# A change to a kernel

A Trainium2 kernel in raw Bass. Each change is traced through the code before it is run; then its result is given, and at the end why.

## The inputs

The reference program's inputs, by name, type and shape:

~~~text
x: float32 [32, 512, 512]
ctx_1024: float32 [32, 77, 512]
L0_xattn_Wq: float32 [512, 1024]
L0_xattn_bq: float32 [1024]
L0_xattn_Wk: float32 [512, 1024]
L0_xattn_bk: float32 [1024]
L0_xattn_Wv: float32 [512, 1024]
L0_xattn_bv: float32 [1024]
L0_xattn_Wo: float32 [1024, 512]
L0_xattn_bo: float32 [512]
L0_xattn_ln_gamma: float32 [512]
L0_xattn_ln_beta: float32 [512]
~~~

## The kernel

This version passes the check below. Parts that the changes do not touch are left out, as marked.

~~~python
from contextlib import ExitStack
import concourse.bass as bass
from concourse import mybir
F32 = mybir.dt.float32
F32R = mybir.dt.float32r
ALU = mybir.AluOpType
ACT = mybir.ActivationFunctionType
AX_X = mybir.AxisListType.X
P = 128
EPS = 1e-5
def three_passes(nc, out, stationary, moving, first, last):
    (s_hi, s_lo), (m_hi, m_lo) = stationary, moving
# ... lines 13 to 17 left out
def build_kernel(nc, x, ctx_in, wq, bq, wk, bk, wv, bv, wo, bo, gamma, beta, out):
    B, S, D = x.shape
    KEYS = ctx_in.shape[1]
    H = wq.shape[1]
    DH = 64
    PAIRS = H // P
    DC = D // P
    QT = S // P
# ... lines 26 to 30 left out
    RT = GROUP // P
    HALF = H // 2
    W2 = 2 * KEYS
    K_SCALE = float(DH) ** -0.5
    assert K_SCALE == 0.125 and D == 512 and S == 512 and H == 1024
# ... lines 36 to 38 left out
    with ExitStack() as whole:
        def sem(name):
            return whole.enter_context(nc.semaphore(name))
        def sb(stack, name, shape, dt=F32):
            return stack.enter_context(nc.sbuf_tensor(name, shape, dt))
        banks = [whole.enter_context(nc.psum_tensor(f"bank{i}", [P, 512], F32)) for i in range(8)]
        wq_s = sb(whole, "wq_s", [P, 2, DC, H], F32R)
        wo_s = sb(whole, "wo_s", [P, 2, PAIRS, D], F32R)
        ident = sb(whole, "ident", [P, P])
        gam = sb(whole, "gam", [P, DC])
        bet = sb(whole, "bet", [P, DC])
# ... lines 50 to 57 stand in the diff
    HALF = g["HALF"]
    wq_s, wo_s, ident, gam, bet, bq_c, minus_half, eps_c = (
        g["wq_s"], g["wo_s"], g["ident"], g["gam"], g["bet"], g["bq_c"], g["minus_half"], g["eps_c"])
    wq, wk, wv, wo, bq, bk, bv = g["wq"], g["wk"], g["wv"], g["wo"], g["bq"], g["bk"], g["bv"]
    k_dram, v_dram, ctx_rows = g["k_dram"], g["v_dram"], g["ctx_rows"]
    with ExitStack() as st:
        wk_s = sb(st, "wk_s", [P, 2, DC, H], F32R)
        wv_s = sb(st, "wv_s", [P, 2, DC, H], F32R)
        w_raw = sb(st, "w_raw", [P, 2, H])
        c_n = sb(st, "c_n", [P, RT, D])
        c_T = sb(st, "c_T", [P, 2, DC, P])
        c_s = sb(st, "c_s", [P, 2, DC, GROUP], F32R)
# ... lines 70 to 74 left out
        stats = sb(st, "c_stats", [P, RT, 6])
        mv = sb(st, "c_mv", [P, RT, 2])
        counts = sb(st, "c_counts", [P, 1])
        var_eps = sb(st, "c_var_eps", [P, RT])
        rstd = sb(st, "c_rstd", [P, RT])
        ps_k = [banks[0], banks[1]]
        ps_v = [[banks[2], banks[3]], [banks[4], banks[5]]]
        ps_t = [banks[6], banks[7]]
# ... lines 83 to 106 left out
        chunks = [(w.rearrange("(c p) n -> c p n", p=P)[c], [ws[:, i, c, :] for i in range(2)])
                  for w, ws in ((wk, wk_s), (wv, wv_s), (wq, wq_s)) for c in range(DC)]
        chunks += [(wo.rearrange("(c a p) n -> c p a n", p=P, a=2)[c],
                    [wo_s[:, i, 2 * c:2 * c + 2, :] for i in range(2)]) for c in range(PAIRS // 2)]
        EARLY = 2 * DC
        block = st.enter_context(nc.Block())
        @block.sync
        def _(sp):
            def load_context(row, t):
                sp.dma_start(c_n[:, t, :], ctx_rows[bass.ds(row, P), :]).then_inc(ctx_loaded[t], 16)
            def load_weight(n):
                if n >= 2:
                    sp.wait_ge(w_split, n - 1)
                dst = w_raw[:, n % 2, :]
                if n >= 3 * DC:
                    dst = dst.rearrange("p (a n) -> p a n", a=2)
                sp.dma_start(dst, chunks[n][0]).then_inc(w_loaded[n % 2], 16)
# ... lines 124 to 135 stand in the diff
                if not last:
                    next_rows = [offset(sp, r * STEP + STEP + t * P) for t in range(RT)]
                    for t in range(RT):
                        sp.wait_ge(c_transposed, RT * r + t + 1)
                        load_context(next_rows[t], t)
                if first:
                    for n in range(EARLY, len(chunks)):
                        load_weight(n)
# ... lines 144 to 149 stand in the diff
        @block.gpsimd
        def _(pool):
            pool.memset(ident[:, :], 0.0).then_inc(consts_made, 1)
            pool.memset(minus_half[:, :], -0.5).then_inc(consts_made, 1)
            pool.memset(eps_c[:, :], EPS).then_inc(consts_made, 1)
            pool.wait_ge(consts_made, 3)
            pool.affine_select(out=ident[:, :], in_=ident[:, :], compare_op=ALU.not_equal, fill=1.0, base=0,
                               pattern=[[-1, P]], channel_multiplier=1).then_inc(consts_made, 1)
            def rstd_of(r):
                pool.wait_ge(c_aggregated, RT * (r + 1))
                pool.tensor_tensor(var_eps[:, :], mv[:, :, 1], eps_c[:, 0:RT], ALU.add).then_inc(c_var_eps, 1)
                pool.wait_ge(c_var_eps, r + 1)
                pool.tensor_tensor(rstd[:, :], var_eps[:, :], minus_half[:, 0:RT], ALU.pow).then_inc(c_rstd_done, 1)
# ... lines 163 to 168 stand in the diff
                for t in range(RT):
                    dve.wait_ge(ctx_loaded[t], 16 * (r + 1))
                    nc.vector.bn_stats(stats[:, t, :], c_n[:, t, :]).then_inc(c_stats_done, 1)
                dve.wait_ge(c_stats_done, RT * (r + 1))
                nc.vector.tensor_copy(counts[:, :], stats[:, RT - 1, 0:1]).then_inc(c_counted, 1)
                for t in range(RT):
                    nc.vector.bn_aggr(mv[:, t, :], stats[:, t, :]).then_inc(c_aggregated, 1)
            def normalise(r):
                for t in range(RT):
                    dve.wait_ge(c_rstd_done, r + 1)
                    nc.vector.tensor_scalar(c_n[:, t, :], c_n[:, t, :], mv[:, t, 0:1], rstd[:, t:t + 1],
                                            ALU.subtract, ALU.mult).then_inc(c_normed, 1)
            def split_weight(n):
                raw = w_raw[:, n % 2, :]
                if n >= 3 * DC:
                    raw = raw.rearrange("p (a n) -> p a n", a=2)
                hi, lo = chunks[n][1]
# ... lines 186 to 188 left out
                nc.vector.tensor_tensor(lo, raw, hi.bitcast(F32), ALU.subtract).then_inc(w_split, 1)
            def split_context(r, t):
                cols = slice(t * P, (t + 1) * P)
                dve.wait_ge(cT_ready, (RT * r + t + 1) * DC)
                nc.vector.tensor_copy(c_s[:, 0, :, cols], c_T[:, t % 2]).then_inc(c_rounded, 1)
                dve.wait_ge(c_rounded, RT * r + t + 1)
                nc.vector.tensor_tensor(c_s[:, 1, :, cols], c_T[:, t % 2], c_s[:, 0, :, cols].bitcast(F32),
                                        ALU.subtract).then_inc(c_split, 1)
# ... lines 197 to 204 stand in the diff
                split_weight(2 + t)
            for n in range(2 + RT, EARLY):
# ... lines 207 to 218 stand in the diff
                        if t >= 2:
                            dve.wait_ge(v_stored[t % 2], 16 * ((RT // 2) * r + 1))
                        elif not first:
                            dve.wait_ge(v_stored[t % 2], 16 * (RT // 2) * r)
                        nc.vector.tensor_tensor(v_st[:, t % 2, n * HALF:(n + 1) * HALF], ps_v[t % 2][n][:, :],
# ... lines 224 to 229 stand in the diff
            group(GROUPS - 1, False, True)
        @block.scalar
        def _(act):
            def evacuate_transposed(r, t):
                act.wait_ge(c_transposed, RT * r + t + 1)
                for c in range(DC):
                    if c == 0:
                        if t >= 2:
                            act.wait_ge(c_split, RT * r + t - 1)
                        elif type(r) is not int or r > 0:
                            act.wait_ge(c_split, RT * r + t - 1)
                    nc.scalar.activation(c_T[:, t % 2, c, :], ps_t[t % 2][:, c * P:(c + 1) * P], ACT.Identity,
                                         bias=bet[:, c:c + 1], scale=gam[:, c:c + 1]).then_inc(cT_ready, 1)
# ... lines 243 to 246 left out
            def group(r, first, last):
                rows = [offset(act, r * STEP + t * P) for t in range(RT)]
                for m in range(PAIRS):
# ... lines 250 to 254 left out
                    nc.scalar.activation(k_st[:, m % 2, :], ps_k[m % 2][:, :], ACT.Identity,
                                         bias=bk_8[:, m:m + 1], scale=K_SCALE).then_inc(k_ready, 1)
# ... lines 257 to 270 left out
        def _(pe):
            def transpose_tile(r, t, start):
# ... lines 273 to 275 left out
                for c in range(DC):
                    last = nc.tensor.transpose(ps_t[t % 2][:, c * P:(c + 1) * P], c_n[:, t, c * P:(c + 1) * P],
# ... lines 278 to 282 left out
            def group(r, first, last):
                pe.wait_ge(c_split, RT * (r + 1))
                for m in range(PAIRS):
# ... lines 286 to 288 left out
                    for c in range(DC):
                        if first and m == 0:
                            pe.wait_ge(w_split, c + 1)
                        mm = three_passes(nc, ps_k[m % 2][:, :], (wk_s[:, 0, c, cols], wk_s[:, 1, c, cols]),
                                          (c_s[:, 0, c, :], c_s[:, 1, c, :]), c == 0, c == DC - 1)
                    mm.then_inc(k_projected, 1)
                for t in range(RT):
                    rows = slice(t * P, (t + 1) * P)
                    for n in range(2):
# ... lines 298 to 300 left out
                        for c in range(DC):
                            if first and t == 0 and n == 0:
                                pe.wait_ge(w_split, DC + c + 1)
                            mm = three_passes(nc, ps_v[t % 2][n][:, :], (c_s[:, 0, c, rows], c_s[:, 1, c, rows]),
                                              (wv_s[:, 0, c, cols], wv_s[:, 1, c, cols]), c == 0, c == DC - 1)
# ... lines 306 to 311 stand in the diff
            group(GROUPS - 1, False, True)
def attend(nc, sem, sb, banks, g):
    B, S, D, KEYS, H = g["B"], g["S"], g["D"], g["KEYS"], g["H"]
    DH, PAIRS, DC, QT, W2 = g["DH"], g["PAIRS"], g["DC"], g["QT"], g["W2"]
# ... lines 316 to 329 stand in the diff
        k_s = sb(st, "k_s", [P, 2, PAIRS, W2], F32R)
        v_in = sb(st, "v_in", [KEYS, PAIRS, 2, DH])
        v_s = sb(st, "v_s", [KEYS, 2, PAIRS, PV], F32R)
        prob = sb(st, "prob", [P, 2, QT, 2, KEYS])
        pT_s = sb(st, "pT_s", [KEYS, 2, 2, 2, S], F32R)
        o_s = sb(st, "o_s", [P, 2, PAIRS, S], F32R)
        o_out = sb(st, "o_out", [P, 2, D])
        bo_b = sb(st, "bo_b", [P, D])
# ... lines 338 to 371 stand in the diff
        vb_split = sem("vb_split")
        q_projected = sem("q_projected")
        q_hi = sem("q_hi")
        q_lo = sem("q_lo")
# ... lines 376 to 383 left out
        o_ready = sem("o_ready")
        o_hi = sem("o_hi")
        o_lo = sem("o_lo")
# ... lines 387 to 393 stand in the diff
        def _(sp):
            def load_x(row, dst, loaded):
                sp.dma_start(dst[:, :, :], x_rows[bass.ds(row, S), :].rearrange("(t p) d -> p t d", p=P)).then_inc(loaded, 16)
            def load_k(key):
                sp.dma_start(k_in[:, :, :], k_dram[:, :, bass.ds(key, KEYS)].rearrange("m p c -> p m c")).then_inc(k_loaded, 16)
            def load_v(key):
                sp.dma_start(v_in[:, :, :, :], v_dram[bass.ds(key, KEYS), :].rearrange("k (m a d) -> k m a d", m=PAIRS, a=2)).then_inc(v_loaded, 16)
            def store_out(b, rows):
# ... lines 402 to 408 stand in the diff
            load_x(0, x_bo, x_reloaded)
            def batch(b, first, last):
                if not last:
                    next_row, next_key = offset(sp, b * S + S), offset(sp, b * KEYS + KEYS)
                if not first:
# ... lines 414 to 420 stand in the diff
                    sp.wait_ge(vb_split, b + 1)
                    load_v(next_key)
                if not first:
                    store_out(b - 1, out_row)
                    load_x(row, x_bo, x_reloaded)
            batch(0, True, False)
            with sp.Fori(1, B - 1) as b:
                batch(b, False, False)
            batch(B - 1, False, True)
            store_out(B - 1, [(B - 1) * S + t * P for t in range(QT)])
            for s in range(2):
                sp.wait_ge(out_stored[s], 16 * (QT // 2) * B)
        @block.gpsimd
        def _(pool):
# ... lines 435 to 445 stand in the diff
                    pool.tensor_tensor(x_bo[:, t, :], x_bo[:, t, :], bo_b[:, :], ALU.add).then_inc(residual_ready, 1)
            def values_low(b):
                pool.wait_ge(vb_rounded, b + 1)
                pool.tensor_tensor(v_halves[1], v_in[:, :, :, :], v_halves[0].bitcast(F32), ALU.subtract).then_inc(vb_split, 1)
            def divide(b, p):
                for h in range(2):
                    pr = prob[:, p % 2, 2 * h:2 * h + 2].rearrange("p t a k -> p (t a) k")
# ... lines 453 to 508 stand in the diff
                    dve.wait_ge(scores_ready, 2 * PAIRS * b)
                for a in range(2):
                    rows, cols = slice(a * DH, (a + 1) * DH), slice(a * KEYS, (a + 1) * KEYS)
                    nc.vector.tensor_copy(k_s[rows, 0, :, cols], k_in[rows]).then_inc(kb_rounded, 1)
                for a in range(2):
                    rows, cols = slice(a * DH, (a + 1) * DH), slice(a * KEYS, (a + 1) * KEYS)
                    dve.wait_ge(kb_rounded, 2 * b + a + 1)
                    nc.vector.tensor_tensor(k_s[rows, 1, :, cols], k_in[rows], k_s[rows, 0, :, cols].bitcast(F32),
                                            ALU.subtract).then_inc(kb_split, 1)
            def query_low(b, p):
                j = PAIRS * b + p
                dve.wait_ge(q_hi, j + 1)
                nc.vector.scalar_tensor_tensor(out=q_s[:, p % 2, 1, :], in0=ps_proj[Q_BANK[p]][:, :],
                                               scalar=bq_c[:, p:p + 1], in1=q_s[:, p % 2, 0, :].bitcast(F32),
                                               op0=ALU.add, op1=ALU.subtract).then_inc(q_lo, 1)
            def maxima(b, p):
                for h in range(2):
                    dve.wait_ge(scores_ready, 2 * (PAIRS * b + p) + h + 1)
                    nc.vector.tensor_reduce(neg_max[:, p % 2, 2 * h:2 * h + 2, :].rearrange("p t a -> p (t a)"),
                                            ps_s[h][:, 0:2 * W2].rearrange("p (t k) -> p t k", k=KEYS),
                                            AX_X, ALU.max, negate=True).then_inc(max_ready, 1)
            def reciprocals(b, p):
                for h in range(2):
                    dve.wait_ge(exp_ready, 2 * (PAIRS * b + p) + h + 1)
                    nc.vector.reciprocal(recip[:, p % 2, 2 * h:2 * h + 2, :], sums[:, p % 2, 2 * h:2 * h + 2, :]).then_inc(recip_ready, 1)
            def probs_low(b, p):
                for a in range(2):
                    dve.wait_ge(pT_hi, 2 * (PAIRS * b + p) + a + 1)
                    nc.vector.tensor_tensor(pT_s[:, p % 2, a, 1, :], ps_pT[a][0:KEYS, :],
                                            pT_s[:, p % 2, a, 0, :].bitcast(F32), ALU.subtract).then_inc(pT_lo, 1)
            def output_low(b, p):
# ... lines 540 to 615 stand in the diff
                if not (first and p < 2):
                    act.wait_ge(scores_ready, 2 * j - 2)
                nc.scalar.activation(q_s[:, p % 2, 0, :], ps_proj[Q_BANK[p]][:, :], ACT.Identity,
                                     bias=bq_c[:, p:p + 1]).then_inc(q_hi, 1)
            def exponentials(b, p, first):
                j = PAIRS * b + p
                if not (first and p < 2):
                    act.wait_ge(probs_transposed, 2 * j - 2)
                for h in range(2):
                    act.wait_ge(max_ready, 2 * j + h + 1)
                    for n in range(4):
                        t, a = 2 * h + n // 2, n % 2
                        last = nc.scalar.activation(prob[:, p % 2, t, a, :], ps_s[h][:, n * KEYS:(n + 1) * KEYS], ACT.Exp,
                                                    bias=neg_max[:, p % 2, t, a:a + 1],
                                                    accum_out=sums[:, p % 2, t, a:a + 1])
                    last.then_inc(exp_ready, 1)
            def probs_high(b, p, first):
                j = PAIRS * b + p
                for a in range(2):
                    act.wait_ge(probs_transposed, 2 * j + a + 1)
# ... lines 636 to 705 stand in the diff
            def score(b, p, n, first):
                j = PAIRS * b + p
                t, way = n // 3, n % 3
                h = t // 2
                if n == 0:
                    pe.wait_ge(q_lo, j + 1)
# ... lines 712 to 716 left out
                mm = nc.tensor.matmul(ps_s[h][:, (t % 2) * W2:(t % 2 + 1) * W2], q_s[:, p % 2, q_part, t * P:(t + 1) * P],
                                      k_s[:, k_part, p, :], start=way == 0, stop=way == 2)
                if n % 6 == 5:
                    mm.then_inc(scores_ready, 1)
            def transpose_prob(b, p, n, first):
# ... lines 722 to 727 left out
                mm = nc.tensor.transpose(ps_pT[a][0:KEYS, t * P:(t + 1) * P], prob[:, p % 2, t, a, :], ident[:, :])
                if t == QT - 1:
                    mm.then_inc(probs_transposed, 1)
            def scores(b, p, first):
                for n in range(3 * QT):
                    score(b, p, n, first)
            def transpose_probs(b, p, first):
                for n in range(2 * QT):
                    transpose_prob(b, p, n, first)
            def scores_and_transposes(b, p, b2, p2, first):
                ahead = QT
                for n in range(3 * QT):
                    score(b, p, n, first)
                    if n >= ahead:
                        transpose_prob(b2, p2, n - ahead, first)
            def weigh_values(b, p, first):
# ... lines 744 to 748 left out
                for a in range(2):
                    pe.wait_ge(pT_lo, 2 * j + a + 1)
                    cols = slice(a * DH, a * DH + P)
                    mm = three_passes(nc, ps_o[p % 2][:, :], (v_s[:, 0, p, cols], v_s[:, 1, p, cols]),
                                      (pT_s[:, p % 2, a, 0, :], pT_s[:, p % 2, a, 1, :]), a == 0, a == 1)
                mm.then_inc(o_ready, 1)
            def project_output(b, is_last):
                for t in range(QT):
                    if t == 0:
                        pe.wait_ge(o_lo, PAIRS * (b + 1))
                    if t < 2:
                        if not is_last:
                            pe.wait_ge(q_lo, PAIRS * (b + 1) + 2 + t)
                    else:
                        pe.wait_ge(out_ready, QT * b + t - 1)
                    rows = slice(t * P, (t + 1) * P)
                    for p in range(PAIRS):
# ... lines 766 to 803 stand in the diff
            project_output(B - 1, True)
def kernel(**inputs):
# ... lines 806 to 826 left out
~~~

## The check

Each version is built for the chip and then run in the instruction-level simulator with its race detector on. The run must end, and the outputs must be finite and agree with the reference within bounds. A version can fail by a data race, a semaphore race, a deadlock, NaN or inf, wrong values, a read of memory that it has not written, or a refusal by the build. The simulator fills memory that was never written with NaN and refuses most reads of bytes that still belong to an earlier tile.

## Change 1, to the kernel above

~~~diff
--- before.py
+++ after.py
@@ -50,8 +50,45 @@
         bq_c = sb(whole, "bq_c", [P, PAIRS])
         minus_half = sb(whole, "minus_half", [P, 4])
         eps_c = sb(whole, "eps_c", [P, 4])
+        x_in = sb(whole, "x_in", [P, QT, D])
+        x_n = sb(whole, "x_n", [P, QT, D])
+        x_stats = sb(whole, "x_stats", [P, QT, 6])
+        x_counts = sb(whole, "x_counts", [P, 1])
+        x_mv = sb(whole, "x_mv", [P, QT, 2])
+        x_var = sb(whole, "x_var", [P, QT])
+        x_rstd = sb(whole, "x_rstd", [P, QT])
+        x_loaded = sem("x_loaded")
+        x_stats_done = sem("x_stats_done")
+        x_counted = sem("x_counted")
+        x_aggregated = sem("x_aggregated")
+        x_var_eps = sem("x_var_eps")
+        x_rstd_done = sem("x_rstd_done")
+        x_normed = sem("x_normed")
+        x_transposed = sem("x_transposed")
+        xT_ready = sem("xT_ready")
         project_context(nc, sem, sb, banks, locals())
         attend(nc, sem, sb, banks, locals())
+def x_statistics(nc, dve, g, b):
+    for t in range(g["QT"]):
+        dve.wait_ge(g["x_loaded"], 16 * (b + 1))
+        nc.vector.bn_stats(g["x_stats"][:, t, :], g["x_in"][:, t, :]).then_inc(g["x_stats_done"], 1)
+def x_aggregate(nc, dve, g, b):
+    QT = g["QT"]
+    dve.wait_ge(g["x_stats_done"], QT * (b + 1))
+    nc.vector.tensor_copy(g["x_counts"][:, :], g["x_stats"][:, QT - 1, 0:1]).then_inc(g["x_counted"], 1)
+    for t in range(QT):
+        nc.vector.bn_aggr(g["x_mv"][:, t, :], g["x_stats"][:, t, :]).then_inc(g["x_aggregated"], 1)
+def x_inverse_deviation(nc, pool, g, b):
+    QT = g["QT"]
+    pool.wait_ge(g["x_aggregated"], QT * (b + 1))
+    pool.tensor_tensor(g["x_var"][:, :], g["x_mv"][:, :, 1], g["eps_c"][:, 0:QT], ALU.add).then_inc(g["x_var_eps"], 1)
+    pool.wait_ge(g["x_var_eps"], b + 1)
+    pool.tensor_tensor(g["x_rstd"][:, :], g["x_var"][:, :], g["minus_half"][:, 0:QT], ALU.pow).then_inc(g["x_rstd_done"], 1)
+def x_normalise(nc, dve, g, b):
+    for t in range(g["QT"]):
+        dve.wait_ge(g["x_rstd_done"], b + 1)
+        nc.vector.tensor_scalar(g["x_n"][:, t, :], g["x_in"][:, t, :], g["x_mv"][:, t, 0:1], g["x_rstd"][:, t:t + 1],
+                                ALU.subtract, ALU.mult).then_inc(g["x_normed"], 1)
 def project_context(nc, sem, sb, banks, g):
     B, D, H, PAIRS, DC, ROWS = g["B"], g["D"], g["H"], g["PAIRS"], g["DC"], g["ROWS"]
     GROUP, GROUPS, STEP, RT, K_SCALE = g["GROUP"], g["GROUPS"], g["STEP"], g["RT"], g["K_SCALE"]
@@ -124,12 +161,9 @@
             load_context(0, 0)
             for dst, src in ((gam, g["gamma"]), (bet, g["beta"]), (bq_c, bq), (bk_c, bk)):
                 sp.dma_start(dst[:, :], src).then_inc(consts_loaded, 16)
-            load_weight(0)
-            load_context(P, 1)
-            load_weight(1)
-            for t in range(2, RT):
+            for t in range(1, RT):
                 load_context(t * P, t)
-            for n in range(2, EARLY):
+            for n in range(EARLY):
                 load_weight(n)
             sp.dma_start(bv_b[:, :], bv.rearrange("(a n) -> a n", a=1).to_broadcast([P, H])).then_inc(bv_loaded, 16)
             def group(r, first, last):
@@ -144,6 +178,7 @@
             group(0, True, False)
             with sp.Fori(1, GROUPS - 1) as r:
                 group(r, False, False)
+            sp.dma_start(g["x_in"][:, :, :], g["x"].rearrange("b s d -> (b s) d")[0:g["S"], :].rearrange("(t p) d -> p t d", p=P)).then_inc(g["x_loaded"], 16)
             for s in range(2):
                 sp.wait_ge(k_stored[s], 16 * (PAIRS // 2) * GROUPS)
                 sp.wait_ge(v_stored[s], 16 * (RT // 2) * GROUPS)
@@ -163,6 +198,7 @@
             rstd_of(0)
             with pool.Fori(1, GROUPS) as r:
                 rstd_of(r)
+            x_inverse_deviation(nc, pool, g, 0)
         @block.vector
         def _(dve):
             def statistics(r):
@@ -197,8 +233,8 @@
             dve.wait_ge(consts_loaded, 64)
             nc.vector.tensor_scalar(bk_8[:, :], bk_c[:, :], K_SCALE, None, ALU.mult).then_inc(bk_scaled, 1)
             statistics(0)
+            normalise(0)
             split_weight(0)
-            normalise(0)
             split_weight(1)
             for t in range(RT):
                 split_context(0, t)
@@ -207,12 +243,16 @@
                 split_weight(n)
             dve.wait_ge(bv_loaded, 16)
             def group(r, first, last):
+                if not last:
+                    statistics(r + 1)
+                    normalise(r + 1)
+                else:
+                    x_statistics(nc, dve, g, 0)
+                    x_aggregate(nc, dve, g, 0)
+                    x_normalise(nc, dve, g, 0)
                 if first:
                     for m in range(PAIRS):
                         split_weight(EARLY + m)
-                if not last:
-                    statistics(r + 1)
-                    normalise(r + 1)
                 for t in range(RT):
                     for n in range(2):
                         dve.wait_ge(v_projected, 2 * RT * r + 2 * t + n + 1)
@@ -224,6 +264,10 @@
                                                 bv_b[:, n * HALF:(n + 1) * HALF], ALU.add).then_inc(v_ready, 1)
                     if not last:
                         split_context(r + 1, t)
+                    else:
+                        dve.wait_ge(g["x_transposed"], t + 1)
+                        nc.vector.tensor_scalar(g["x_in"][:, t, :], ps_t[t % 2][:, :], gam[:, t:t + 1], bet[:, t:t + 1],
+                                                ALU.mult, ALU.add).then_inc(g["xT_ready"], 1)
             group(0, True, False)
             with dve.Fori(1, GROUPS - 1) as r:
                 group(r, False, False)
@@ -306,6 +350,14 @@
                         mm.then_inc(v_projected, 1)
                     if not last:
                         transpose_tile(r + 1, t, False)
+                    else:
+                        pe.wait_ge(g["x_normed"], g["QT"])
+                        if t >= 2:
+                            pe.wait_ge(g["xT_ready"], t - 1)
+                        for q in range(g["QT"]):
+                            mm = nc.tensor.transpose(ps_t[t % 2][:, q * P:(q + 1) * P],
+                                                     g["x_n"][:, q, t * P:(t + 1) * P], ident[:, :])
+                        mm.then_inc(g["x_transposed"], 1)
             group(0, True, False)
             with pe.Fori(1, GROUPS - 1) as r:
                 group(r, False, False)
@@ -316,14 +368,13 @@
     wq_s, wo_s, ident, gam, bet, bq_c, minus_half, eps_c = (
         g["wq_s"], g["wo_s"], g["ident"], g["gam"], g["bet"], g["bq_c"], g["minus_half"], g["eps_c"])
     x, bo, out, k_dram, v_dram = g["x"], g["bo"], g["out"], g["k_dram"], g["v_dram"]
+    x_in, x_n = g["x_in"], g["x_n"]
+    x_loaded, x_normed, x_transposed, xT_ready = g["x_loaded"], g["x_normed"], g["x_transposed"], g["xT_ready"]
     x_rows = x.rearrange("b s d -> (b s) d")
     out_rows = out.rearrange("b s d -> (b s) d")
     PV = 3 * DH
     with ExitStack() as st:
-        x_in = sb(st, "x_in", [P, QT, D])
         x_bo = sb(st, "x_bo", [P, QT, D])
-        x_n = sb(st, "x_n", [P, QT, D])
-        x_T = sb(st, "x_T", [P, 2, S])
         x_s = sb(st, "x_s", [P, 2, DC, S], F32R)
         q_s = sb(st, "q_s", [P, 2, 2, S], F32R)
         k_in = sb(st, "k_in", [P, PAIRS, KEYS])
@@ -338,34 +389,20 @@
         neg_max = sb(st, "neg_max", [P, 2, QT, 2])
         sums = sb(st, "sums", [P, 2, QT, 2])
         recip = sb(st, "recip", [P, 2, QT, 2])
-        stats = sb(st, "x_stats", [P, QT, 6])
-        mv = sb(st, "x_mv", [P, QT, 2])
-        counts = sb(st, "x_counts", [P, 1])
-        var_eps = sb(st, "x_var_eps", [P, QT])
-        rstd = sb(st, "x_rstd", [P, QT])
         v_halves = [v_s[:, i].rearrange("k m (a d) -> k m a d", a=3)[:, :, 0:3:2, :] for i in range(2)]
         ps_proj = [banks[0], banks[1]]
         ps_s = [banks[2], banks[3]]
         ps_pT = [banks[4], banks[5]]
         ps_o = [banks[6], banks[7]]
         bo_loaded = sem("bo_loaded")
-        x_loaded = sem("x_loaded")
         x_reloaded = sem("x_reloaded")
         k_loaded = sem("k_loaded")
         v_loaded = sem("v_loaded")
         zeroed = sem("zeroed")
-        x_stats_done = sem("x_stats_done")
-        x_aggregated = sem("x_aggregated")
-        x_var_eps = sem("x_var_eps")
-        x_counted = sem("x_counted")
-        x_rstd_done = sem("x_rstd_done")
-        x_normed = sem("x_normed")
         residual_ready = sem("residual_ready")
-        x_transposed = sem("x_transposed")
-        xT_even = sem("xT_even")
-        xT_odd = sem("xT_odd")
         x_rounded = sem("x_rounded")
-        x_split = sem("x_split")
+        x_split_v = sem("x_split_v")
+        x_split_g = sem("x_split_g")
         kb_rounded = sem("kb_rounded")
         kb_split = sem("kb_split")
         vb_rounded = sem("vb_rounded")
@@ -387,7 +424,7 @@
         out_projected = sem("out_projected")
         out_ready = sem("out_ready")
         out_stored = [sem("out_stored0"), sem("out_stored1")]
-        Q_BANK = [0, 1, 0, 1, 0, 1, 0, 1]
+        Q_BANK = [0, 1, 0, 1, 1, 1, 1, 1]
         OUT_BANK = [1, 0, 1, 0]
         block = st.enter_context(nc.Block())
         @block.sync
@@ -402,7 +439,6 @@
                 for t in range(QT):
                     sp.wait_ge(out_ready, QT * b + t + 1)
                     sp.dma_start(out_rows[bass.ds(rows[t], P), :], o_out[:, t % 2, :]).then_inc(out_stored[t % 2], 16)
-            load_x(0, x_in, x_loaded)
             sp.dma_start(bo_b[:, :], bo.rearrange("(a n) -> a n", a=1).to_broadcast([P, D])).then_inc(bo_loaded, 16)
             load_k(0)
             load_v(0)
@@ -414,7 +450,8 @@
                     row = offset(sp, b * S)
                     out_row = [offset(sp, b * S + (t * P - S)) for t in range(QT)]
                 if not last:
-                    sp.wait_ge(x_normed, QT * (b + 1))
+                    sp.wait_ge(x_split_v, DC // 2 * (b + 1))
+                    sp.wait_ge(x_split_g, DC // 2 * (b + 1))
                     load_x(next_row, x_in, x_loaded)
                     sp.wait_ge(kb_split, 2 * b + 2)
                     load_k(next_key)
@@ -435,11 +472,11 @@
             pool.memset(k_s[:, :, :, :].bitcast(F32), 0.0).then_inc(zeroed, 1)
             pool.memset(v_s[:, :, :, :].bitcast(F32), 0.0).then_inc(zeroed, 1)
             pool.wait_ge(zeroed, 2)
-            def rstd_of(b):
-                pool.wait_ge(x_aggregated, QT * (b + 1))
-                pool.tensor_tensor(var_eps[:, :], mv[:, :, 1], eps_c[:, 0:QT], ALU.add).then_inc(x_var_eps, 1)
-                pool.wait_ge(x_var_eps, b + 1)
-                pool.tensor_tensor(rstd[:, :], var_eps[:, :], minus_half[:, 0:QT], ALU.pow).then_inc(x_rstd_done, 1)
+            def x_low(b):
+                for c in range(DC // 2, DC):
+                    pool.wait_ge(x_rounded, DC * b + c + 1)
+                    pool.tensor_tensor(x_s[:, 1, c, :], x_in[:, c, :], x_s[:, 0, c, :].bitcast(F32),
+                                       ALU.subtract).then_inc(x_split_g, 1)
             def residual(b, tiles):
                 for t in tiles:
                     pool.wait_ge(x_reloaded, 16 * (b + 1))
@@ -453,56 +490,53 @@
                     rc = recip[:, p % 2, 2 * h:2 * h + 2].rearrange("p t a -> p (t a)")
                     pool.wait_ge(recip_ready, 2 * (PAIRS * b + p) + h + 1)
                     pool.tensor_tensor(pr, pr, rc[:, :, None].to_broadcast([P, 4, KEYS]), ALU.mult).then_inc(probs_ready, 1)
-            rstd_of(0)
+            x_low(0)
             pool.wait_ge(bo_loaded, 16)
             def batch(b, first, last):
-                divide(b, 0)
-                values_low(b)
-                divide(b, 1)
-                if not last:
-                    rstd_of(b + 1)
-                for p in range(2, PAIRS):
-                    divide(b, p)
+                if not first:
+                    divide(b - 1, 7)
+                for p in range(1, PAIRS):
+                    if p == 7 and not last:
+                        x_low(b + 1)
+                    divide(b, p - 1)
+                    if p == 2:
+                        values_low(b)
+                        if not last:
+                            x_inverse_deviation(nc, pool, g, b + 1)
                     if 3 <= p < 3 + QT:
                         residual(b, [p - 3])
             batch(0, True, False)
             with pool.Fori(1, B - 1) as b:
                 batch(b, False, False)
             batch(B - 1, False, True)
+            divide(B - 1, 7)
         @block.vector
         def _(dve):
-            def statistics(b, tiles):
-                for t in tiles:
-                    dve.wait_ge(x_loaded, 16 * (b + 1))
-                    nc.vector.bn_stats(stats[:, t, :], x_in[:, t, :]).then_inc(x_stats_done, 1)
+            def statistics(b):
+                x_statistics(nc, dve, g, b)
             def aggregate(b):
-                dve.wait_ge(x_stats_done, QT * (b + 1))
-                nc.vector.tensor_copy(counts[:, :], stats[:, QT - 1, 0:1]).then_inc(x_counted, 1)
-                for t in range(QT):
-                    nc.vector.bn_aggr(mv[:, t, :], stats[:, t, :]).then_inc(x_aggregated, 1)
-            def normalise_x(b, tiles):
-                for t in tiles:
-                    dve.wait_ge(x_rstd_done, b + 1)
-                    nc.vector.tensor_scalar(x_n[:, t, :], x_in[:, t, :], mv[:, t, 0:1], rstd[:, t:t + 1],
-                                            ALU.subtract, ALU.mult).then_inc(x_normed, 1)
+                x_aggregate(nc, dve, g, b)
+            def normalise_x(b):
+                x_normalise(nc, dve, g, b)
             def values_high(b, first):
                 dve.wait_ge(v_loaded, 16 * (b + 1))
                 if not first:
                     dve.wait_ge(o_ready, PAIRS * b)
                 nc.vector.tensor_copy(v_halves[0], v_in[:, :, :, :]).then_inc(vb_rounded, 1)
-            def split_x(b, chunks):
-                for c in chunks:
-                    if c % 2:
-                        dve.wait_ge(x_transposed, DC * b + c + 1)
-                        nc.vector.tensor_scalar(x_T[:, 1, :], ps_proj[1][:, :], gam[:, c:c + 1], bet[:, c:c + 1],
-                                                ALU.mult, ALU.add).then_inc(xT_odd, 1)
-                        dve.wait_ge(xT_odd, DC // 2 * b + c // 2 + 1)
-                    else:
-                        dve.wait_ge(xT_even, DC // 2 * b + c // 2 + 1)
-                    nc.vector.tensor_copy(x_s[:, 0, c, :], x_T[:, c % 2, :]).then_inc(x_rounded, 1)
+            def shift_x(b, c):
+                dve.wait_ge(x_transposed, DC * b + c + 1)
+                nc.vector.tensor_scalar(x_in[:, c, :], ps_proj[0][:, :], gam[:, c:c + 1], bet[:, c:c + 1],
+                                        ALU.mult, ALU.add).then_inc(xT_ready, 1)
+            def round_x(b):
+                dve.wait_ge(q_projected, PAIRS * b)
+                for c in range(DC):
+                    dve.wait_ge(xT_ready, DC * b + c + 1)
+                    nc.vector.tensor_copy(x_s[:, 0, c, :], x_in[:, c, :]).then_inc(x_rounded, 1)
+            def x_low(b):
+                for c in range(DC // 2):
                     dve.wait_ge(x_rounded, DC * b + c + 1)
-                    nc.vector.tensor_tensor(x_s[:, 1, c, :], x_T[:, c % 2, :], x_s[:, 0, c, :].bitcast(F32),
-                                            ALU.subtract).then_inc(x_split, 1)
+                    nc.vector.tensor_tensor(x_s[:, 1, c, :], x_in[:, c, :], x_s[:, 0, c, :].bitcast(F32),
+                                            ALU.subtract).then_inc(x_split_v, 1)
             def split_keys(b, first):
                 dve.wait_ge(k_loaded, 16 * (b + 1))
                 if not first:
@@ -540,76 +574,67 @@
                 dve.wait_ge(o_hi, PAIRS * b + p + 1)
                 nc.vector.tensor_tensor(o_s[:, 1, p, :], ps_o[p % 2][:, :], o_s[:, 0, p, :].bitcast(F32),
                                         ALU.subtract).then_inc(o_lo, 1)
-            def add_residual(b, first):
-                for t in range(QT):
+            def add_residual(b, tiles):
+                for t in tiles:
                     dve.wait_ge(out_projected, QT * b + t + 1)
                     dve.wait_ge(residual_ready, QT * b + t + 1)
                     if t >= 2:
                         dve.wait_ge(out_stored[t % 2], 16 * ((QT // 2) * b + 1))
-                    elif not first:
+                    elif type(b) is not int or b > 0:
                         dve.wait_ge(out_stored[t % 2], 16 * (QT // 2) * b)
                     nc.vector.tensor_tensor(o_out[:, t % 2, :], ps_proj[OUT_BANK[t]][:, :], x_bo[:, t, :],
                                             ALU.add).then_inc(out_ready, 1)
-            statistics(0, range(QT))
-            aggregate(0)
-            normalise_x(0, range(QT))
-            split_x(0, range(DC))
+            for c in range(DC):
+                nc.vector.tensor_copy(x_s[:, 0, c, :], x_in[:, c, :]).then_inc(x_rounded, 1)
+            x_low(0)
             dve.wait_ge(zeroed, 2)
             def batch(b, first, last):
-                split_keys(b, first)
-                query_low(b, 0)
-                if not first:
-                    probs_low(b - 1, 6)
-                query_low(b, 1)
-                if not first:
-                    probs_low(b - 1, 7)
-                    output_low(b - 1, 6)
-                maxima(b, 0)
-                reciprocals(b, 0)
-                query_low(b, 2)
-                if not first:
-                    output_low(b - 1, 7)
-                values_high(b, first)
-                maxima(b, 1)
-                reciprocals(b, 1)
-                probs_low(b, 0)
-                if not last:
-                    statistics(b + 1, range(QT))
-                    aggregate(b + 1)
-                    normalise_x(b + 1, range(QT))
-                if not first:
-                    add_residual(b - 1, False)
-                for p in range(3, PAIRS):
+                for p in range(PAIRS):
+                    one, two, three = (None if first and p < lag else (b - (p < lag), (p - lag) % PAIRS) for lag in (1, 2, 3))
+                    if p == 7 and not last:
+                        round_x(b + 1)
                     query_low(b, p)
-                    maxima(b, p - 1)
-                    reciprocals(b, p - 1)
-                    probs_low(b, p - 2)
+                    if p == 2 and not first:
+                        output_low(*three)
+                    if one:
+                        maxima(*one)
                     if p == 7 and not last:
-                        split_x(b + 1, range(0, 2))
-                    output_low(b, p - 3)
-                maxima(b, 7)
-                if not last:
-                    split_x(b + 1, range(2, DC))
-                reciprocals(b, 7)
-                output_low(b, 5)
+                        x_low(b + 1)
+                    if p == 0:
+                        split_keys(b, first)
+                    if one:
+                        reciprocals(*one)
+                    if two:
+                        probs_low(*two)
+                    if p != 2 and three:
+                        output_low(*three)
+                    if 3 <= p < 3 + DC and not last:
+                        shift_x(b + 1, p - 3)
+                    if p == 2:
+                        values_high(b, first)
+                        if not last:
+                            statistics(b + 1)
+                            aggregate(b + 1)
+                        if not first:
+                            add_residual(b - 1, [0])
+                        if not last:
+                            normalise_x(b + 1)
+                        if not first:
+                            add_residual(b - 1, range(1, QT))
             batch(0, True, False)
             with dve.Fori(1, B - 1) as b:
                 batch(b, False, False)
             batch(B - 1, False, True)
+            maxima(B - 1, 7)
+            reciprocals(B - 1, 7)
             probs_low(B - 1, 6)
+            output_low(B - 1, 5)
             probs_low(B - 1, 7)
             output_low(B - 1, 6)
             output_low(B - 1, 7)
-            add_residual(B - 1, False)
+            add_residual(B - 1, range(QT))
         @block.scalar
         def _(act):
-            def scale_x(b, chunks, first):
-                for c in chunks:
-                    act.wait_ge(x_transposed, DC * b + c + 1)
-                    if not (first and c < 2):
-                        act.wait_ge(x_split, DC * b + c - 1)
-                    nc.scalar.activation(x_T[:, 0, :], ps_proj[0][:, :], ACT.Identity,
-                                         bias=bet[:, c:c + 1], scale=gam[:, c:c + 1]).then_inc(xT_even, 1)
             def query_high(b, p, first):
                 j = PAIRS * b + p
                 act.wait_ge(q_projected, j + 1)
@@ -636,70 +661,63 @@
                     if not (first and p < 2):
                         act.wait_ge(o_ready, j - 1)
                     nc.scalar.activation(pT_s[:, p % 2, a, 0, :], ps_pT[a][0:KEYS, :], ACT.Copy).then_inc(pT_hi, 1)
-            def output_high(b, p, first):
+            def output_high(b, p):
                 act.wait_ge(o_ready, PAIRS * b + p + 1)
-                if not first:
+                if type(b) is not int or b > 0:
                     act.wait_ge(out_projected, QT * b)
                 nc.scalar.activation(o_s[:, 0, p, :], ps_o[p % 2][:, :], ACT.Copy).then_inc(o_hi, 1)
-            scale_x(0, range(0, DC, 2), True)
             def batch(b, first, last):
-                query_high(b, 0, first)
-                if not first:
-                    probs_high(b - 1, 6, False)
-                query_high(b, 1, first)
-                if not first:
-                    probs_high(b - 1, 7, False)
-                    output_high(b - 1, 6, True)
-                exponentials(b, 0, first)
-                query_high(b, 2, first)
-                if not first:
-                    output_high(b - 1, 7, True)
-                exponentials(b, 1, first)
-                probs_high(b, 0, first)
-                for p in range(3, PAIRS):
+                for p in range(PAIRS):
+                    one, two, three = (None if first and p < lag else (b - (p < lag), (p - lag) % PAIRS) for lag in (1, 2, 3))
                     query_high(b, p, first)
-                    exponentials(b, p - 1, first)
-                    probs_high(b, p - 2, first)
-                    if p == 7 and not last:
-                        scale_x(b + 1, [0], False)
-                    output_high(b, p - 3, first)
-                if not last:
-                    scale_x(b + 1, [2], False)
-                exponentials(b, 7, first)
-                output_high(b, 5, first)
+                    if p == 2 and not first:
+                        output_high(*three)
+                    if one:
+                        exponentials(*one, first)
+                    if two:
+                        probs_high(*two, first)
+                    if p != 2 and three:
+                        output_high(*three)
             batch(0, True, False)
             with act.Fori(1, B - 1) as b:
                 batch(b, False, False)
             batch(B - 1, False, True)
+            exponentials(B - 1, 7, False)
             probs_high(B - 1, 6, False)
+            output_high(B - 1, 5)
             probs_high(B - 1, 7, False)
-            output_high(B - 1, 6, True)
-            output_high(B - 1, 7, True)
+            output_high(B - 1, 6)
+            output_high(B - 1, 7)
         @block.tensor
         def _(pe):
-            def transpose_x(b, chunks, first):
-                for c in chunks:
-                    if c == 0:
-                        pe.wait_ge(x_normed, QT * (b + 1))
-                    if c < 2 and not first:
-                        pe.wait_ge(q_lo, PAIRS * b - 1 + c)
-                    if c >= 2:
-                        pe.wait_ge((xT_even, xT_odd)[c % 2], DC // 2 * b + 1)
-                    for t in range(QT):
-                        last = nc.tensor.transpose(ps_proj[c % 2][:, t * P:(t + 1) * P],
-                                                   x_n[:, t, c * P:(c + 1) * P], ident[:, :])
-                    last.then_inc(x_transposed, 1)
+            def transpose_x(b, c, first):
+                if c == 0:
+                    pe.wait_ge(x_normed, QT * (b + 1))
+                    if first:
+                        pe.wait_ge(q_lo, 3)
+                    else:
+                        pe.wait_ge(out_ready, QT * (b - 1))
+                else:
+                    pe.wait_ge(xT_ready, DC * b + c)
+                for t in range(QT):
+                    last = nc.tensor.transpose(ps_proj[0][:, t * P:(t + 1) * P],
+                                               x_n[:, t, c * P:(c + 1) * P], ident[:, :])
+                last.then_inc(x_transposed, 1)
             def project_queries(b, p, first):
-                if p in (2, 5, 6, 7) or (first and p in (3, 4)):
-                    pe.wait_ge(q_lo, PAIRS * b + p - 1)
-                elif p in (3, 4):
-                    pe.wait_ge(out_ready, QT * (b - 1) + p)
                 if p == 0:
-                    pe.wait_ge(xT_even, DC // 2 * (b + 1))
+                    pe.wait_ge(xT_ready, DC * (b + 1))
+                elif p == 3 and not first:
+                    pe.wait_ge(out_ready, QT * (b - 1) + 3)
+                elif p == 1 and not first:
+                    pe.wait_ge(q_lo, PAIRS * b)
+                elif p == 2:
+                    pe.wait_ge(q_lo, PAIRS * b + 1)
+                elif p >= 4 or p == 3:
+                    pe.wait_ge(q_lo, PAIRS * b + (2 if p == 3 else p))
                 cols = slice(p * P, (p + 1) * P)
                 for c in range(DC):
                     if p == 0:
-                        pe.wait_ge(x_split, DC * b + c + 1)
+                        pe.wait_ge((x_split_v, x_split_g)[c // 2], DC // 2 * b + c % 2 + 1)
                     mm = three_passes(nc, ps_proj[Q_BANK[p]][:, :], (wq_s[:, 0, c, cols], wq_s[:, 1, c, cols]),
                                       (x_s[:, 0, c, :], x_s[:, 1, c, :]), c == 0, c == DC - 1)
                 mm.then_inc(q_projected, 1)
@@ -766,38 +784,28 @@
                         mm = three_passes(nc, ps_proj[OUT_BANK[t]][:, :], (o_s[:, 0, p, rows], o_s[:, 1, p, rows]),
                                           (wo_s[:, 0, p, :], wo_s[:, 1, p, :]), p == 0, p == PAIRS - 1)
                     mm.then_inc(out_projected, 1)
-            transpose_x(0, range(DC), True)
             def batch(b, first, last):
-                project_queries(b, 0, first)
-                if not first:
-                    transpose_probs(b - 1, 6, False)
-                project_queries(b, 1, first)
-                if first:
-                    scores(b, 0, first)
-                else:
-                    scores_and_transposes(b, 0, b - 1, 7, False)
-                    weigh_values(b - 1, 6, False)
-                project_queries(b, 2, first)
-                if not first:
-                    weigh_values(b - 1, 7, False)
-                scores_and_transposes(b, 1, b, 0, first)
-                if not first:
-                    project_output(b - 1, False)
-                for p in range(3, PAIRS):
+                for p in range(PAIRS):
+                    one, two, three = (None if first and p < lag else (b - (p < lag), (p - lag) % PAIRS) for lag in (1, 2, 3))
                     project_queries(b, p, first)
-                    scores_and_transposes(b, p - 1, b, p - 2, first)
-                    if p == 7 and not last:
-                        transpose_x(b + 1, range(0, 2), False)
-                    weigh_values(b, p - 3, first)
-                scores(b, 7, first)
-                if not last:
-                    transpose_x(b + 1, range(2, DC), False)
-                weigh_values(b, 5, first)
+                    if p == 2 and not first:
+                        weigh_values(*three, first)
+                    if two:
+                        scores_and_transposes(*one, *two, first)
+                    elif one:
+                        scores(*one, first)
+                    if p != 2 and three:
+                        weigh_values(*three, first)
+                    if p == 2 and not first:
+                        project_output(b - 1, False)
+                    if 3 <= p < 3 + DC and not last:
+                        transpose_x(b + 1, p - 3, first)
             batch(0, True, False)
             with pe.Fori(1, B - 1) as b:
                 batch(b, False, False)
             batch(B - 1, False, True)
-            transpose_probs(B - 1, 6, False)
+            scores_and_transposes(B - 1, 7, B - 1, 6, False)
+            weigh_values(B - 1, 5, False)
             transpose_probs(B - 1, 7, False)
             weigh_values(B - 1, 6, False)
             weigh_values(B - 1, 7, False)
~~~

### Trace

1. Hunks in order.
- `build_kernel`: moves x_in, x_n, the statistics buffers and nine x semaphores to the outer stack, and adds four helpers.
- Context SP: contexts load before weights, and batch 0's `x_in` load comes after the loop.
- Context Pool: adds the x deviation.
- Context DVE: normalise and statistics come earlier; the last group runs x statistics, normalise and shift out of `ps_t`.
- Context PE: the last group transposes x_n into banks 6 and 7.
- `attend`: drops x_T, splits x_split into `_v` and `_g`, and sets `Q_BANK = [0,1,0,1,1,1,1,1]`.
- DVE, ACT and PE bodies become loops over p with lags 1, 2 and 3.

2. Space and names. x_in and x_n are 4*512*4 = 8 KiB each. In the context phase the visible large buffers are wq_s, wo_s, wk_s and wv_s (32 KiB each), w_raw 8, c_n 8 (if RT is 4), c_T 4 and c_s 16. That gives 164, and 180 with x_in and x_n. Hidden staging buffers add to this, so no exact total can be formed; a pair of k tiles, a pair of v tiles and bv_b would add about 16. The Trainium skill's SBUF page gives about 208 KiB usable. `attend` shrinks by x_T. The helpers use `g["eps_c"]` and `g["QT"]`, both of them locals of `build_kernel`.

3. Context start: can weights starve? SP issues weights 0 and 1, then weight 2 waits for w_split 1. DVE reaches `split_weight(0)` after `normalise(0)`, which needs only contexts 0..3, all issued earlier. In group 0, DVE runs `statistics(1)` first. SP issues those contexts before weights 8..15, on c_transposed 1..4, which PE meets before its group. Weight 15 waits for w_split 14, and the eight splits supply it. No cycle.

4. Context last group, r = GROUPS-1. SP has issued x_in with +16. DVE does four bn_stats, waits x_stats_done 4, and aggregates; Pool waits x_aggregated 4 after its own loop; normalise follows, and x_normed becomes 4. Is `ps_t` still held? PE began the group with `pe.wait_ge(c_split, RT * (r + 1))`, and each c_split follows the cT_ready of its tile, so banks 6 and 7 have been evacuated. For t=2 PE waits xT_ready 1, for t=3 xT_ready 2: the right bank each time. DVE writes `x_in[:, t, :]` after x_transposed t+1, which follows x_normed 4, so no normalise read remains. All four chunks get `gam[:, t]`, matching `t * P:(t + 1) * P`.

5. Crossing blocks. DVE rounds x_in in `attend` with no wait on xT_ready. It rests on the boundary between the two Blocks; the Block's code is not printed. Semaphore values carry over: x_loaded 16, x_transposed 4, xT_ready 4, x_normed 4. The later waits `DC * b` with b=1 begin at 4, which agrees.

6. x_s and x_in lifetimes. DVE `x_low(0)` does c=0,1 and Pool c=2,3. PE waits `(x_split_v, x_split_g)[c // 2]` for 2b + c%2 + 1: values 1, 2, 1, 2 at b=0. SP reloads x_in after both reach 2(b+1); each low follows x_rounded for its chunk, so all readers are done. `round_x(b+1)` waits q_projected 8(b+1), so every projection has read x_s. Pool's write follows x_rounded, inheriting that order. Pool's operands are all SBUF, which is legal.

7. Bank 0. Sequence in a middle batch b=1: q0, q2, output t=1, t=3, then transposes c=0..3 at p=3..6.
- q0 waits xT_ready 8, so batch 1's chunks have left.
- q2 waits q_lo 9.
- Output t=1 waits q_lo 8+2+1 = 11, which is q2.
- t=3 waits out_ready 4*0+2.
- Transpose c=0 is called with b=2 and waits out_ready 4*(2-1) = 4, so t=3 is read.
- Later chunks wait xT_ready 8+c, the previous read.
- In batch 0, c=0 waits q_lo 3, which is q2.

8. Bank 1. q1 waits q_lo 8, the previous q7. Output t=0 waits q_lo 10, which is q1; t=2 waits out_ready 1. q3 waits out_ready 3, which is t=2. q4..q7 wait q_lo 8+p, the predecessor's read. In batch 0, q3 waits q_lo 2. q_lo follows q_hi, so the ACT read is covered too. In the tail, t=0 has no q_lo wait, but score (B-1,7) waited q_lo 8B on the same PE queue, before its outputs.

9. Could the pipelined loops wait on each other? At p=0, b=1:
- PE: q(1,0), scores(0,7) with transposes(0,6), weigh(0,5).
- DVE: query_low(1,0), maxima(0,7), split_keys(1) on scores_ready 16, reciprocals(0,7), probs_low(0,6), output_low(0,5). Scores(0,7) are issued without needing any of the later items.
- Transposes(0,6) need Pool's divide(0,6), at p=7 of batch 0 after `x_low(1)`; that needs round_x(1), which needs q(0,7), issued by PE before any score of that step.
- PE reaches q(0,7) once transpose chunk 3 has seen xT_ready 4+3, from shift c=2 at DVE p=5, and q_lo 7 from p=6.

10. Step p=2, b=1.
- PE: q2, weigh(0,7), scores(1,1) with transposes(1,0), project_output(0).
- DVE: query_low, output_low(0,7), maxima, reciprocals, probs_low(1,0), values_high, statistics(2), residual 0, normalise, residuals 1..3.
- values_high waits o_ready 8, from weigh(0,7).
- statistics(2) waits for SP, whose load is first in its batch.
- Pool: divide(1,0) from p=1, then divide(1,1), values_low(1), deviation(2), each fed earlier in DVE order.
- Residual t=2 waits out_stored 16*1. SP reaches store_out(0) after kb_split 4 (DVE p=0) and vb_split 2 (values_low, before this point). x_bo residuals come from batch 0.

No circle.

11. Slots of the prob, sums and pT buffers. exponentials(j) waits probs_transposed 2j-2. PE emitted transposes j-3 with scores j-2 and transposes j-2 with scores j-1, so prob slots are free and ACT is never stuck behind an unissued transpose. probs_high waits o_ready j-1, from weigh j-2. output_high(1,0) waits out_projected 4, from PE's p=2; output_high(0,7) in a loop waits 4*(b-1) = 0. For Python b=0, `0 - False` is an int, so the guards skip correctly. Register minus bool should be taken as an integer; nothing printed shows a refusal.

12. Tails. PE: scores(7) with transposes(6), weigh 5, transposes 7, weigh 6, 7, outputs. DVE, ACT and Pool follow the same order, and Pool's final divide(B-1,7) feeds transposes 7. The first-batch helper arguments keep first with p<2 only for pairs 0 and 1. The inner waits of `score` and `transpose_prob` are left out.

13. Weighing. No printed line gives a fault. The riskiest access is the batch-0 x_in/ps_t work in the last context group, closed by `pe.wait_ge(c_split, RT * (r + 1))` and `pe.wait_ge(g["x_normed"], g["QT"])`; next comes bank 0 reuse, closed by `pe.wait_ge(out_ready, QT * (b - 1))`. What remains is the hidden SBUF total and the hidden waits. The forecast is a pass.

Verdict before the run: it passes the check (chance of passing: 82 in 100).

### Result

The version passed the check.

## Why change 1 passed

A near version deadlocked:

~~~text
DeadlockException: Deadlock detected!
simulate(): machine quiescent with 40 timeline(s) still parked — deadlock:
  core 0 I-1593: parked on SemWait { wait: SyncWait { sync_type: semaphore, id: 108, ant_name: Some("xT_ready"), wait_mode: sem_ge_imm, wait_value: Some(1), wait_reg: None }, receive_overhead_ns: 29 }
  core 0 I-1612: parked on DeviceA
~~~

From that version to this one:

~~~diff
--- before.py
+++ after.py
@@ -265,8 +265,7 @@
                     if not last:
                         split_context(r + 1, t)
-                if last:
-                    for c in range(DC):
-                        dve.wait_ge(g["x_transposed"], c + 1)
-                        nc.vector.tensor_scalar(g["x_in"][:, c, :], ps_t[c % 2][:, :], gam[:, c:c + 1], bet[:, c:c + 1],
+                    else:
+                        dve.wait_ge(g["x_transposed"], t + 1)
+                        nc.vector.tensor_scalar(g["x_in"][:, t, :], ps_t[t % 2][:, :], gam[:, t:t + 1], bet[:, t:t + 1],
                                                 ALU.mult, ALU.add).then_inc(g["xT_ready"], 1)
             group(0, True, False)
~~~

The easiest place to break is the last context group, where PE and DVE alternate over `ps_t`. PE projects V for tile t, then transposes x chunk t, and at t=2 it runs `pe.wait_ge(g["xT_ready"], t - 1)`, that is 1, before the V projection of t=3. DVE must therefore deliver the first shift without needing that projection.

It does so because the `else:` branch sits inside the tile loop. After the two V additions of t=0 it waits `dve.wait_ge(g["x_transposed"], t + 1)`, which PE has signalled once x_normed is 4, and increments xT_ready. x_normed comes from statistics and normalise before the loop, and Pool's part there waits only on x_aggregated and on its own x_var_eps.

In the near version the shifts stood under `if last:` after the whole loop. DVE then needed v_projected for t=3 before any shift, while PE would not issue that projection before xT_ready reached 1. The message shows exactly a `SemWait` on xT_ready with `wait_value: Some(1)`. Its other lines are cut, so DVE's counter-wait on v_projected is likely, not printed. The rule comes from the code: each engine runs its queue in order, so a signal placed behind a wait that needs it never comes. RT = 4 is inferred; its value is left out.

On a chip. No chip run of this version is shown, and a pass in the simulator leaves that open.

The trace in hindsight. The forecast was right. Step 4 came nearest: it gives "for t=2 PE waits xT_ready 1" and the right bank, but it used the wait for bank safety. It never checked that DVE issues the first shift before waiting for V of t=3, the point the near version broke on. Step 9 asked the cycle question only for `attend`, and step 13 named c_split and x_normed instead.

One small false step: step 1, "moves" ... "nine x semaphores". Eight move; xT_ready is new and stands in for xT_even and xT_odd.

The result settles the hidden space total (step 2), the register minus bool (step 11), the block boundary (step 5) and the unprinted waits of `score` and `transpose_prob` (step 12), for the build and the simulator only.

To carry over. When a wait inside one engine's tile loop depends on another engine's signal, run both loops side by side and check that the signal is issued before that engine waits for anything the first engine issues later.
